# A change to a kernel

A Trainium2 kernel in raw Bass. Each change is traced through the code before it is run; then its result is given, and at the end why.

## The inputs

The reference program's inputs, by name, type and shape:

~~~text
x: float32 [128, 32, 256]
ctx_512: float32 [128, 257, 128]
L0_xattn_Wq: float32 [256, 256]
L0_xattn_bq: float32 [256]
L0_xattn_Wk: float32 [128, 256]
L0_xattn_bk: float32 [256]
L0_xattn_Wv: float32 [128, 256]
L0_xattn_bv: float32 [256]
L0_xattn_Wo: float32 [256, 256]
L0_xattn_bo: float32 [256]
L0_attn_W_qkv: float32 [256, 768]
L0_attn_W_out: float32 [256, 256]
L0_attn_b_out: float32 [256]
L0_ffn_Wr: float32 [8, 256]
L0_ffn_W1: float32 [8, 1024, 256]
L0_ffn_W2: float32 [8, 256, 512]
~~~

## The kernel

This version passes the check below. Parts that the changes do not touch are left out, as marked.

~~~python
from contextlib import ExitStack
import concourse.bass as bass
from concourse import mybir
F32 = mybir.dt.float32
F32R = mybir.dt.float32r
I32 = mybir.dt.int32
U32 = mybir.dt.uint32
ALU = mybir.AluOpType
ACT = mybir.ActivationFunctionType
AX_X = mybir.AxisListType.X
P = 128
Q = 32
D = 256
CD = 128
KV = 257
H = 16
DH = D // H
BT = P // Q
HC = H // 2
KT = 3
KROWS = (P, P, KV - 2 * P)
EPS = 1e-5
E = 8
F = 512
K = 2
DVE_LINKS = 30
POOL_LINKS = 4
def SLOT_TILES(tiles):
    return K * tiles + E
class Chain:
    def __init__(self, eng, sem):
        self.eng, self.sem, self.base, self.n = eng, sem, 0, 0
    def done(self, ins, wait=None):
        self.n += 1
        ins.then_inc(self.sem, 1)
        if wait:
            wait(self.eng, self.sem, self.base + self.n)
        else:
            self.eng.wait_ge(self.sem, self.base + self.n)
def perceiver(nc, x, ctxT, Wq, bq, Wk, bk, Wv, bvT, WoR, bo, Wqkv, Wout, bout, ident_d, hmask_d, cos_d, sin_d,
              causal_d, WrT, W1T, W2T, tri_d, rev_d, tid_d, out):
    TILES = x.shape[1]
    assert TILES % 2 == 0 and TILES >= 6
    xs = nc.dram_tensor("slot_rows", (SLOT_TILES(TILES) * P, D), F32, kind="Internal").ap()
    ys = nc.dram_tensor("slot_outputs", (SLOT_TILES(TILES) * P, D), F32, kind="Internal").ap()
    with ExitStack() as whole:
        def kept(name, shape, dt=F32):
            return whole.enter_context(nc.sbuf_tensor(name, shape, dt))
        X = kept("X", [P, TILES, D])
        ident = kept("ident", [P, P])
# ... lines 51 to 54 left out
def attentions(nc, X, ident, mhalf, xs, x, ctxT, Wq, bq, Wk, bk, Wv, bvT, WoR, bo, Wqkv, Wout, bout, ident_d,
               hmask_d, cos_d, sin_d, causal_d):
    TILES = X.shape[1]
    LAST = TILES - 1
    CW = BT * KV
    with ExitStack() as ctx:
        def sb(name, shape, dt=F32):
            return ctx.enter_context(nc.sbuf_tensor(name, shape, dt))
        def pb(name, shape, dt=F32):
            return ctx.enter_context(nc.psum_tensor(name, shape, dt))
        def sem(name):
            return ctx.enter_context(nc.semaphore(name))
        zeros = sb("zeros", [P, 8, D])
# ... lines 68 to 77 left out
        bo_s = sb("bo_s", [P, D])
        bout_s = sb("bout_s", [P, D])
        hmask = sb("hmask", [P, HC])
        cos_s = sb("cos_s", [P, DH])
        sin_s = sb("sin_s", [P, DH])
        causal = sb("causal", [P, Q])
        neg1 = sb("neg1", [P, P], F32R)
        stat = sb("stat", [P, 2, 6])
        mv = sb("mv", [P, 2, 2])
        rstd = sb("rstd", [P, 2])
        vareps = sb("vareps", [P, 2])
        xn1 = sb("xn1", [P, D])
        xT1 = sb("xT1", [P, 2, P])
        qT = sb("qT", [P, 2, 2, P])
        qblk = sb("qblk", [P, 2, 2, HC, Q])
        kT = sb("kT", [P, 2, 2, KV])
        vS = sb("vS", [P, 2, KT, H, DH + 1])
        mx = sb("mx", [P, 2, 4])
        mdiag = sb("mdiag", [P, 2, 4, P], F32R)
        pT = sb("pT", [P, 2, KT, H * Q])
        rs = sb("rs", [P, BT, 4])
        on = sb("on", [P, BT, 4, DH])
        oT = sb("oT", [64, 4, BT, Q])
        tmp = sb("tmp", [P, D])
        xn2 = sb("xn2", [P, D])
        xT2 = sb("xT2", [P, 2, P])
        rot = sb("rot", [P, 2 * D])
        swp = sb("swp", [P, 2 * D])
        v2 = sb("v2", [P, D])
        qkT = sb("qkT", [P, 4, P])
        qblk2 = sb("qblk2", [P, 2, BT, HC, Q])
        s2 = sb("s2", [P, H, Q])
        m2 = sb("m2", [P, H])
        r2 = sb("r2", [P, H])
        l2 = sb("l2", [P, H])
        pT2 = sb("pT2", [P, H * Q])
        o2 = sb("o2", [P, D])
        o2T = sb("o2T", [P, 2, P])
        psP = [pb(f"psP{i}", [P, 512]) for i in range(2)]
        psA = [pb(f"psA{i}", [P, 512]) for i in range(2)]
        psB = [pb(f"psB{i}", [P, 512]) for i in range(2)]
        psO = pb("psO", [P, 512])
        psX = pb("psX", [P, 512])
        oV = psO[:, 0:BT * 4 * (DH + 1)].rearrange("p (b g d) -> p b g d", b=BT, g=4)
        x_in = [sem("x_in0"), sem("x_in1")]
        w_in = sem("w_in")
        ctx_in = [sem("ctx_in0"), sem("ctx_in1")]
        ones_set = sem("ones_set")
        k_mm = sem("k_mm")
        k_ev = sem("k_ev")
        v_mm = sem("v_mm")
        v_ev = sem("v_ev")
        a_mm = sem("a_mm")
        max_done = sem("max_done")
        d_ready = sem("d_ready")
        sb_mm = sem("sb_mm")
        exp_done = sem("exp_done")
# ... lines 135 to 137 left out
        qblk_ready = sem("qblk_ready")
        var1 = sem("var1")
        var2 = sem("var2")
        rstd1 = sem("rstd1")
        rstd2 = sem("rstd2")
        ln1 = sem("ln1")
        step_mm = sem("step_mm")
        step_ready = sem("step_ready")
# ... lines 146 to 152 left out
        N_W = 16
        def wait_apart(eng, semaphore, value):
            eng.wait_ge(semaphore, value)
            if not isinstance(value, int):
                eng.sem_inc(carried, 1)
        STEPS = ((9, "P0", "P1", 0), (None, 1, None, 2), (None, 3, 4, 5), (None, 6, 7, 8))
        ORDER = [s for row in STEPS for s in row if s is not None]
        def lag(s):
            return 2 if s == 9 else 1
        def steps_of(tau, first, last):
            if first:
                return ["P0", "P1"]
            return [s for s in ORDER if not (last and isinstance(s, str)) and not (
                isinstance(tau, int) and tau == 1 and s == 9)]
        def step_at(tau, b, where, first, last):
            s = STEPS[b][where]
            mine = steps_of(tau, first, last)
# ... lines 170 to 176 left out
        def final_steps():
            n = 15 + (LAST - 2) * 12 + 10
            return [(9, LAST - 1, n)] + [(e, LAST, n + 1 + e) for e in range(10)]
        ALL_STEPS = 15 + (LAST - 2) * 12 + 21
        def ctx_wait(eng, tau, par):
            eng.wait_ge(ctx_in[par], (tau - par) * 8 + 16)
        def over_tiles(eng, body, chain=None, links=0):
            body(0, 0, True, False)
            body(1, 1, False, False)
            start = chain.n if chain else 0
            with eng.Fori(0, (TILES - 4) // 2) as j:
                if chain:
                    chain.base = j * links
                body(2 * j + 2, 0, False, False)
                body(2 * j + 3, 1, False, False)
            if chain:
                assert chain.n - start == links, chain.n - start
                chain.base = ((TILES - 4) // 2 - 1) * links
            body(LAST - 1, 0, False, False)
            body(LAST, 1, False, True)
        block = ctx.enter_context(nc.Block())
        @block.sync
        def _(sp):
            sp.dma_start(X[:, 0:1, :], x[:, 0:1, :]).then_inc(x_in[0], 16)
            for dst, src in ((ident, ident_d), (wq, Wq), (bq_s, bq), (hmask, hmask_d), (wk, Wk), (wv, Wv),
                             (bk_s, bk)):
                sp.dma_start(dst[:], src).then_inc(w_in, 16)
            def load_ctx(tau, par):
                sp.dma_start(cT[:, par, :], ctxT[:, bass.ds(tau * CW, CW)]).then_inc(ctx_in[par], 16)
            load_ctx(0, 0)
            load_ctx(1, 1)
            sp.dma_start(X[:, 1:TILES, :], x[:, 1:TILES, :]).then_inc(x_in[1], 16)
            for dst, src in ((wo, WoR), (bv_s, bvT), (bo_s, bo), (wqkv, Wqkv), (cos_s, cos_d), (sin_s, sin_d),
                             (causal, causal_d), (wout, Wout), (bout_s, bout)):
                sp.dma_start(dst[:], src).then_inc(w_in, 16)
            with sp.Fori(0, (TILES - 2) // 2) as j:
                sp.wait_ge(v_mm, 16 * j + 8)
                load_ctx(2 * j + 2, 0)
                sp.wait_ge(v_mm, 16 * j + 16)
                load_ctx(2 * j + 3, 1)
            sp.wait_ge(ones_set, 3)
            for r in range(0, SLOT_TILES(TILES), 8):
                n = min(8, SLOT_TILES(TILES) - r)
                sp.dma_start(xs[r * P:(r + n) * P, :].rearrange("(p r) d -> p r d", p=P),
                             zeros[:, 0:n, :]).then_inc(x_out, 16)
            sp.wait_ge(x_out, 16 * (-(-SLOT_TILES(TILES) // 8)))
        @block.gpsimd
        def _(pool):
            chain = Chain(pool, pool_chain)
            chain.done(pool.memset(mhalf[:], -0.5))
            pool.wait_ge(w_in, 16 * N_W)
            def inv_std(k, tau, var, done):
                wait_apart(pool, var, tau + 1)
                chain.done(pool.tensor_scalar(vareps[:, k:k + 1], mv[:, k, 1:2], EPS, None, ALU.add))
                pool.tensor_tensor(rstd[:, k:k + 1], vareps[:, k:k + 1], mhalf[:], ALU.pow).then_inc(done, 1)
            def spread_q(tau, par, b):
                g = 4 * tau + b
                pool.wait_ge(q_ready, tau + 1)
                if not (isinstance(tau, int) and g < 2):
                    pool.wait_ge(sb_mm, 3 * (g - 1))
                src = qT[:, par, :, b * Q:(b + 1) * Q]
                pool.tensor_tensor(qblk[:, b % 2], src.unsqueeze(2).to_broadcast([P, 2, HC, Q]),
                                   hmask[:].unsqueeze(1).unsqueeze(3).to_broadcast([P, 2, HC, Q]),
                                   ALU.mult).then_inc(qblk_ready, 1)
            def spread_q2(n):
                pool.wait_ge(tr_copied, n)
                for c in range(2):
                    src = qkT[:, c, :].rearrange("p (b q) -> p b q", b=BT)
                    ins = pool.tensor_tensor(qblk2[:, c], src.unsqueeze(2).to_broadcast([P, BT, HC, Q]),
                                             hmask[:].unsqueeze(1).unsqueeze(3).to_broadcast([P, BT, HC, Q]),
                                             ALU.mult)
                ins.then_inc(step_ready, 1)
            def body(tau, par, first, last):
                for b in range(BT):
                    if b == 2 and not first:
                        spread_q2(tau)
                    if b < 3:
                        spread_q(tau, par, b + 1)
                    elif not last:
                        spread_q(tau + 1, 1 - par, 0)
                    if b == 0 and not first:
                        inv_std(1, tau - 1, var2, rstd2)
                    if b == 1 and not (last or isinstance(tau, int) and tau + 2 > LAST):
                        inv_std(0, tau + 2, var1, rstd1)
            inv_std(0, 0, var1, rstd1)
            inv_std(0, 1, var1, rstd1)
            spread_q(0, 0, 0)
            over_tiles(pool, body, chain, POOL_LINKS)
            inv_std(1, LAST, var2, rstd2)
            spread_q2(LAST + 1)
        @block.scalar
        def _(act):
            act.wait_ge(w_in, 16 * N_W)
            def step_copy(dst, src, n, sem2=None):
                act.wait_ge(step_mm, n + 1)
                ins = act.activation(dst, src, ACT.Identity)
                ins.then_inc(sem2 or step_ready, 1)
            def x2v(t):
                return psX[:, 0:2 * P].rearrange("p (c n) -> p c n", c=2)
            def keys(g, par_g, first=False):
                for c in range(2):
                    act.wait_ge(k_mm, 2 * g + c + 1)
                    if not first:
                        act.wait_ge(sb_mm, 3 * (g - 1))
                    act.activation(kT[:, par_g, c, :], psP[c][:, 0:KV], ACT.Identity,
                                   bias=bk_s[:, c:c + 1]).then_inc(k_ev, 1)
            def exps(g, par_g, first=False):
                for t in range(KT):
                    r = KROWS[t]
                    act.wait_ge(sb_mm, 3 * g + t + 1)
                    if not first:
                        act.wait_ge(pv_mm, g - 1)
                    act.activation(pT[0:r, par_g, t, :], psB[(3 * par_g + t) % 2][0:r, :],
                                   ACT.Exp).then_inc(exp_done, 1)
            def slot(tau, b, where, first, last):
                at = step_at(tau, b, where, first, last)
                if not at:
                    return
                s, n = at
                if s == "P0":
                    step_copy(xT1[:], x2v(0), n)
                elif s != "P1":
                    epi(tau - lag(s), s, n)
            def epi(tau, e, n):
                if e == 2:
                    step_copy(xT2[:], x2v(0), n)
                elif e == 4:
                    step_copy(v2[:], psX[:, 0:D], n)
                elif e == 5:
                    step_copy(qkT[:], psX[:, :].rearrange("p (c n) -> p c n", c=4), n, tr_copied)
                elif e == 6:
                    act.wait_ge(sub_done, tau + 1)
                    act.activation(s2[:], s2[:], ACT.Exp, scale=DH ** -0.5).then_inc(exp2_done, 1)
                elif e == 7:
                    step_copy(o2[:], psX[:, 0:D], n)
                elif e == 8:
                    step_copy(o2T[:], x2v(0), n)
            def body(tau, par, first, last):
                for b in range(BT):
                    g = 4 * tau + b
                    slot(tau, b, 0, first, last)
                    if not (last and b == 3):
                        keys(g + 1, (b + 1) % 2, first=first and b == 0)
                    slot(tau, b, 1, first, last)
                    slot(tau, b, 2, first, last)
                    exps(g, b % 2, first=first and b < 2)
                    slot(tau, b, 3, first, last)
# ... lines 324 to 326 left out
            for e, tau, n in final_steps():
                epi(tau, e, n)
        @block.vector
        def _(dve):
            chain = Chain(dve, dve_chain)
            dve.memset(neg1[:].bitcast(F32), -1.0).then_inc(ones_set, 1)
            dve.memset(vS[:, :, :, :, DH:DH + 1], 1.0).then_inc(ones_set, 1)
            dve.memset(zeros[:], 0.0).then_inc(ones_set, 1)
            dve.wait_ge(x_in[0], 16)
            def norm(k, tau, src, dst, var, rdy, done):
                chain.done(dve.bn_stats(stat[:, k], src), wait_apart)
                dve.bn_aggr(mv[:, k], stat[:, k]).then_inc(var, 1)
                dve.wait_ge(var, tau + 1)
                dve.wait_ge(rdy, tau + 1)
                dve.tensor_scalar(dst, src, mv[:, k, 0:1], rstd[:, k:k + 1], ALU.subtract, ALU.mult).then_inc(done, 1)
            def xi(tau):
                return X[:, bass.ds(tau, 1), :].rearrange("p a d -> p (a d)")
            def query(tau, par, n, first):
                dve.wait_ge(step_mm, n + 1)
                if not first:
                    dve.wait_ge(qblk_ready, 4 * (tau - 1))
                chain.done(dve.tensor_tensor(qT[:, par], psX[:, 0:2 * P].rearrange("p (c n) -> p c n", c=2),
                                             bq_s[:].unsqueeze(2).to_broadcast([P, 2, P]), ALU.add))
                chain.done(dve.tensor_scalar(qT[:, par], qT[:, par], DH ** -0.5, None, ALU.mult))
                dve.sem_inc(q_ready, 1)
                dve.sem_inc(step_ready, 1)
            def values(g, par_g, first=False):
                dve.wait_ge(v_mm, 2 * g + 1)
                if not first:
                    dve.wait_ge(pv_mm, g - 1)
                dve.tensor_copy(vS[:, par_g, 0:2, :, 0:DH],
                                psP[0][:, :].rearrange("p (t h d) -> p t h d", t=2, h=H)).then_inc(v_ev, 1)
                dve.wait_ge(v_mm, 2 * g + 2)
                dve.tensor_copy(vS[0:1, par_g, 2, :, 0:DH],
                                psP[1][0:1, 0:D].rearrange("p (h d) -> p h d", h=H)).then_inc(v_ev, 1)
            def maxima(g, par_g, first=False):
                for a in range(4):
                    dve.wait_ge(a_mm, 4 * g + a + 1)
                    dve.reduce_max(mx[:, par_g, a:a + 1], psA[a % 2][:, 0:KV], AX_X).then_inc(max_done, 1)
                dve.wait_ge(max_done, 4 * g + 4)
                if not first:
                    dve.wait_ge(sb_mm, 3 * (g - 1))
                dve.tensor_tensor(mdiag[:, par_g], ident[:].unsqueeze(1).to_broadcast([P, 4, P]),
                                  mx[:, par_g].unsqueeze(2).to_broadcast([P, 4, P]),
                                  ALU.mult).then_inc(d_ready, 1)
            def norm_o(tau):
                dve.wait_ge(pv_mm, 4 * tau + 4)
                chain.done(dve.reciprocal(rs[:], oV[:, :, :, DH]))
                dve.tensor_tensor(on[:], oV[:, :, :, 0:DH], rs[:].unsqueeze(3).to_broadcast([P, BT, 4, DH]),
                                  ALU.mult).then_inc(on_ready, 1)
            def epi(tau, e, n):
                if e == 0:
                    dve.wait_ge(step_mm, n + 1)
                    dve.tensor_tensor(oT[:].rearrange("p c b q -> p b c q"),
                                      psX[0:64, :].rearrange("p (b c q) -> p b c q", b=BT, c=4),
                                      bv_s[:].unsqueeze(1).unsqueeze(3).to_broadcast([64, BT, 4, Q]),
                                      ALU.add).then_inc(step_ready, 1)
                elif e == 1:
                    dve.wait_ge(step_mm, n + 1)
                    chain.done(dve.tensor_tensor(tmp[:], psX[:, 0:D], bo_s[:], ALU.add))
                    chain.done(dve.tensor_tensor(xi(tau), xi(tau), tmp[:], ALU.add), wait_apart)
                    norm(1, tau, xi(tau), xn2[:], var2, rstd2, step_ready)
                elif e == 3:
                    dve.wait_ge(step_mm, n + 1)
                    ps = psX[:, :].rearrange("p (h f e) -> p h f e", f=DH // 2, e=2)
                    sv = swp[:].rearrange("p (h f e) -> p h f e", f=DH // 2, e=2)
                    sn = sin_s[:].rearrange("p (f e) -> p f e", e=2)
                    for e2 in range(2):
                        dve.tensor_tensor(sv[:, :, :, e2], ps[:, :, :, 1 - e2],
                                          sn[:, :, e2].unsqueeze(1).to_broadcast([P, 2 * H, DH // 2]), ALU.mult)
                    chain.done(dve.tensor_tensor(rot[:].rearrange("p (h d) -> p h d", d=DH),
                                                 psX[:, :].rearrange("p (h d) -> p h d", d=DH),
                                                 cos_s[:].unsqueeze(1).to_broadcast([P, 2 * H, DH]), ALU.mult))
                    dve.tensor_tensor(rot[:], rot[:], swp[:], ALU.add).then_inc(step_ready, 1)
                elif e == 6:
                    dve.wait_ge(step_mm, n + 1)
                    chain.done(dve.transpose(s2[:].rearrange("p h k -> p (h k)"), psX[:, :]))
                    chain.done(dve.tensor_tensor(s2[:], s2[:], causal[:].unsqueeze(1).to_broadcast([P, H, Q]), ALU.add))
                    chain.done(dve.reduce_max(m2[:], s2[:], AX_X))
                    dve.tensor_tensor(s2[:], s2[:], m2[:].unsqueeze(2).to_broadcast([P, H, Q]),
                                      ALU.subtract).then_inc(sub_done, 1)
                    dve.wait_ge(exp2_done, tau + 1)
                    chain.done(dve.reduce_sum(l2[:], s2[:], AX_X))
                    chain.done(dve.reciprocal(r2[:], l2[:]))
                    chain.done(dve.tensor_tensor(s2[:], s2[:], r2[:].unsqueeze(2).to_broadcast([P, H, Q]), ALU.mult))
                    dve.transpose(pT2[:], s2[:].rearrange("p h k -> p (h k)")).then_inc(step_ready, 1)
                elif e == 9:
                    dve.wait_ge(step_mm, n + 1)
                    chain.done(dve.tensor_tensor(tmp[:], psX[:, 0:D], bout_s[:], ALU.add))
                    dve.tensor_tensor(xi(tau), xi(tau), tmp[:], ALU.add).then_inc(step_ready, 1)
            def slot(tau, par, b, where, first, last):
                at = step_at(tau, b, where, first, last)
                if not at:
                    return
                s, n = at
                if s == "P1":
                    query(tau + 1, 1 - par, n, first)
                elif s != "P0":
                    epi(tau - lag(s), s, n)
            def body(tau, par, first, last):
                for b in range(BT):
                    g = 4 * tau + b
                    maxima(g, b % 2, first=first and b < 2)
                    slot(tau, par, b, 0, first, last)
                    if b == 0 and not first:
                        norm_o(tau - 1)
                    slot(tau, par, b, 1, first, last)
                    if not (last and b == 3):
                        values(g + 1, (b + 1) % 2, first=first and b == 0)
                    slot(tau, par, b, 2, first, last)
                    if b == 2 and not (isinstance(tau, int) and tau + 2 > LAST):
                        norm(0, tau + 2, xi(tau + 2), xn1[:], var1, rstd1, ln1)
                    slot(tau, par, b, 3, first, last)
            norm(0, 0, X[:, 0, :], xn1[:], var1, rstd1, ln1)
            dve.wait_ge(x_in[1], 16)
            query(0, 0, 1, True)
            norm(0, 1, X[:, 1, :], xn1[:], var1, rstd1, ln1)
            values(0, 0, first=True)
            over_tiles(dve, body, chain, DVE_LINKS)
            norm_o(LAST)
            for e, tau, n in final_steps():
                epi(tau, e, n)
        @block.tensor
        def _(pe):
            pe.wait_ge(ones_set, 2)
            pe.wait_ge(w_in, 16 * N_W)
            def keys(tau, par, b, first=False):
                g = 4 * tau + b
                if b == 0:
                    ctx_wait(pe, tau, par)
                for c in range(2):
                    if not first:
                        pe.wait_ge(v_ev, 2 * g - 1 + c)
                    pe.matmul(psP[c][:, 0:KV], wk[:, c * P:(c + 1) * P], cT[:, par, b * KV:(b + 1) * KV],
                              start=True, stop=True).then_inc(k_mm, 1)
            def values(tau, par, b):
                g = 4 * tau + b
                pe.wait_ge(k_ev, 2 * g + 1)
                for t in range(2):
                    mm = pe.matmul(psP[0][:, t * D:(t + 1) * D], cT[:, par, b * KV + t * P:b * KV + (t + 1) * P],
                                   wv[:], start=True, stop=True)
                mm.then_inc(v_mm, 1)
                pe.wait_ge(k_ev, 2 * g + 2)
                pe.matmul(psP[1][0:1, 0:D], cT[:, par, b * KV + 2 * P:(b + 1) * KV], wv[:],
                          start=True, stop=True).then_inc(v_mm, 1)
            def score_rows(g, par_g, first=False):
                pe.wait_ge(qblk_ready, g + 1)
                pe.wait_ge(k_ev, 2 * g + 2)
                for a in range(4):
                    if not (first and a < 2):
                        pe.wait_ge(max_done, 4 * g + a - 1)
                    pe.matmul(psA[a % 2][:, 0:KV], qblk[:, par_g, a // 2, 4 * (a % 2):4 * (a % 2) + 4, :],
                              kT[:, par_g, a // 2, :], start=True, stop=True).then_inc(a_mm, 1)
            def score_cols(g, par_g, first=False):
                pe.wait_ge(d_ready, g + 1)
                for t in range(KT):
                    r = KROWS[t]
                    bank = psB[(3 * par_g + t) % 2]
                    if not (first and t < 2):
                        pe.wait_ge(exp_done, 3 * g + t - 1)
                    pe.matmul(bank[:, :], neg1[:], mdiag[:, par_g], start=True, stop=False, skip_group_check=True)
                    for c in range(2):
                        mm = pe.matmul(bank[0:r, c * 256:(c + 1) * 256], kT[:, par_g, c, t * P:t * P + r],
                                       qblk[:, par_g, c], start=False, stop=True, skip_group_check=True)
                    mm.then_inc(sb_mm, 1)
            def weigh(g, par_g, b, tau, first_tile):
                pe.wait_ge(v_ev, 2 * g + 2)
                if b == 0 and not first_tile:
# ... lines 495 to 504 left out
            def transposes(src, n, m=P):
                for i in range(n):
                    mm = pe.transpose(psX[0:m, i * P:(i + 1) * P], src(i), ident[:])
                mm.then_inc(step_mm, 1)
            def p_step(tau, k, n):
                if k == 0:
                    pe.wait_ge(ln1, tau + 1)
                    if n is not None:
                        pe.wait_ge(step_ready, n)
                    transposes(lambda i: xn1[:, i * P:(i + 1) * P], 2)
                else:
                    pe.wait_ge(step_ready, n)
                    for m in range(2):
                        for c in range(2):
                            mm = pe.matmul(psX[:, m * P:(m + 1) * P], wq[:, c, m * P:(m + 1) * P], xT1[:, c, :],
                                           start=(c == 0), stop=(c == 1))
                    mm.then_inc(step_mm, 1)
            def epi(tau, e, n):
                if e in (0, 7):
                    wait_apart(pe, step_ready, n)
                else:
                    pe.wait_ge(step_ready, n)
                if e == 0:
                    wait_apart(pe, on_ready, tau + 1)
                    transposes(lambda b: on[:, b].rearrange("p g d -> p (g d)"), BT, 64)
                elif e == 1:
                    for c in range(4):
                        mm = pe.matmul(psX[:, 0:D], oT[:, c], wo[:, c, :], start=(c == 0), stop=(c == 3))
                    mm.then_inc(step_mm, 1)
                elif e == 2:
                    transposes(lambda i: xn2[:, i * P:(i + 1) * P], 2)
                elif e in (3, 4):
                    w = 2 * D if e == 3 else D
                    o = 0 if e == 3 else 2 * D
                    for c in range(2):
                        mm = pe.matmul(psX[:, 0:w], xT2[:, c, :], wqkv[:, c, o:o + w], start=(c == 0), stop=(c == 1))
                    mm.then_inc(step_mm, 1)
                elif e == 5:
                    transposes(lambda i: rot[:, i * P:(i + 1) * P], 4)
                elif e == 6:
                    for b in range(BT):
                        for c in range(2):
                            mm = pe.matmul(psX[b * Q:(b + 1) * Q, c * 256:(c + 1) * 256],
                                           qkT[:, 2 + c, b * Q:(b + 1) * Q], qblk2[:, c, b], start=(c == 0), stop=True,
                                           skip_group_check=True)
                    mm.then_inc(step_mm, 1)
                elif e == 7:
                    for h in range(H):
                        for b in range(BT):
                            s = slice(b * Q, (b + 1) * Q)
                            mm = pe.matmul(psX[s, h * DH:(h + 1) * DH], pT2[s, h * Q:(h + 1) * Q],
                                           v2[s, h * DH:(h + 1) * DH], start=(h == 0), stop=True,
                                           skip_group_check=True)
                    mm.then_inc(step_mm, 1)
                elif e == 8:
                    transposes(lambda i: o2[:, i * P:(i + 1) * P], 2)
                elif e == 9:
                    for c in range(2):
                        mm = pe.matmul(psX[:, 0:D], o2T[:, c, :], wout[:, c, :], start=(c == 0), stop=(c == 1))
                    mm.then_inc(step_mm, 1)
            def slot(tau, b, where, first, last):
                at = step_at(tau, b, where, first, last)
                if not at:
                    return
                s, n = at
                if isinstance(s, str):
                    p_step(tau + 1, int(s[1]), n)
                else:
                    epi(tau - lag(s), s, n)
            def body(tau, par, first, last):
                for b in range(BT):
                    g = 4 * tau + b
                    score_rows(g, b % 2, first=first and b == 0)
                    slot(tau, b, 0, first, last)
                    if not (last and b == 3):
                        if b < 3:
                            keys(tau, par, b + 1)
                        else:
                            keys(tau + 1, 1 - par, 0)
                    slot(tau, b, 1, first, last)
                    if b > 0:
                        weigh(g - 1, (b - 1) % 2, b - 1, tau, first)
                    elif not first:
                        weigh(g - 1, 1, 3, tau - 1, False)
                    if b < 3:
                        values(tau, par, b + 1)
                    elif not last:
                        values(tau + 1, 1 - par, 0)
                    slot(tau, b, 2, first, last)
                    score_cols(g, b % 2, first=first and b == 0)
                    slot(tau, b, 3, first, last)
# ... lines 596 to 603 left out
def experts(nc, X, ident, mhalf, xs, ys, WrT, W1T, W2T, tri_d, rev_d, tid_d, out):
    TILES = X.shape[1]
    NS = SLOT_TILES(TILES)
    FC = F // P
    GS = min(8, TILES // 2)
    with ExitStack() as ctx:
        def sb(name, shape, dt=F32):
            return ctx.enter_context(nc.sbuf_tensor(name, shape, dt))
        def pb(name, shape, dt=F32):
            return ctx.enter_context(nc.psum_tensor(name, shape, dt))
        def sem(name):
            return ctx.enter_context(nc.semaphore(name))
        XN = sb("XN", [P, TILES, D])
# ... lines 617 to 636 left out
        first = sb("first", [P, K, TILES])
# ... lines 638 to 651 left out
        pos = sb("pos", [P, K, TILES], U32)
# ... lines 653 to 669 left out
        w_in = sem("w_in2")
        ones_set = sem("ones_set2")
# ... lines 672 to 703 left out
        @block.sync
        def _(sp):
            for dst, src in ((wr, WrT), (tri, tri_d), (rev, rev_d), (tid, tid_d)):
                sp.dma_start(dst[:], src).then_inc(r_in, 16)
            for e in range(E):
                sp.dma_start(w1[:, e], W1T[:, e]).then_inc(w_in, 16)
                sp.dma_start(w2[:, e], W2T[:, e]).then_inc(w_in, 16)
            sp.wait_ge(scattered, 16 * K * TILES)
            def load(t, par):
                sp.dma_start(xrow[:, par], xs[bass.ds(t * P, P), :]).then_inc(xrow_in[par], 16)
            def store(t, par):
                sp.wait_ge(y_ready, t + 1)
                sp.dma_start(ys[bass.ds(t * P, P), :], yrow[:, par]).then_inc(y_out[par], 16)
            load(0, 0)
            load(1, 1)
            sp.wait_ge(tx_mm, 1)
            load(2, 0)
            sp.wait_ge(tx_mm, 2)
            load(3, 1)
            store(0, 0)
            with sp.Fori(0, NS // 2 - 2) as j:
                for par in range(2):
                    sp.wait_ge(tx_mm, 2 * j + par + 3)
                    load(2 * j + par + 4, par)
                    store(2 * j + par + 1, 1 - par)
            for t in range(NS - 3, NS):
                store(t, t % 2)
            with sp.Fori(0, TILES // GS) as j:
                for s in range(GS):
                    sp.wait_ge(summed, GS * j + s + 1)
                    sp.dma_start(out[bass.ds((GS * j + s) * P, P), :], picked[:, s, 0, :]).then_inc(row_out[s], 16)
            for s in range(GS):
                sp.wait_ge(row_out[s], 16 * (TILES // GS))
        @block.gpsimd
        def _(pool):
            chain = Chain(pool, pool_chain)
            pool.wait_ge(var3_ready, 1)
            chain.done(pool.tensor_scalar(ve3[:], var3[:], EPS, None, ALU.add))
            pool.tensor_tensor(rstd3[:], ve3[:], mhalf[:].to_broadcast([P, TILES]), ALU.pow).then_inc(rstd_ready, 1)
            with pool.Fori(0, TILES // 2) as j:
                for par in range(2):
                    pool.wait_ge(xb_ready, 2 * j + par + 1)
                    pool.tensor_copy(XN[:, bass.ds(2 * j + par, 1), :].rearrange("p a d -> p (a d)"),
                                     xb[:, par]).then_inc(kept_xn, 1)
            pool.wait_ge(kept_xn, TILES)
            pool.wait_ge(pos_ready, 1)
            for i in range(TILES):
                for k in range(K):
                    pool.indirect_dma_start(xs, bass.IndirectOffsetOnAxis(ap=pos[:, k, i:i + 1], axis=0),
                                            XN[:, i, :], None).then_inc(scattered, 16)
            for par in range(2):
                pool.wait_ge(y_out[par], 16 * (NS // 2))
            for i in range(TILES):
                s = i % GS
                if i >= GS:
                    pool.wait_ge(row_out[s], 16 * (i // GS))
                for k in range(K):
                    pool.indirect_dma_start(picked[:, s, k, :], None, ys,
                                            bass.IndirectOffsetOnAxis(ap=pos[:, k, i:i + 1], axis=0)
                                            ).then_inc(picked_in[s], 16)
        @block.scalar
        def _(act):
            with act.Fori(0, TILES // 2) as j:
                for par in range(2):
                    act.wait_ge(xb_mm, 2 * j + par + 1)
                    act.activation(xbT[:, par], psT[:, 0:D].rearrange("p (c n) -> p c n", c=2),
                                   ACT.Identity).then_inc(xbT_ready, 1)
            act.wait_ge(gap_ready, 1)
            act.activation(egap[:], gap[:], ACT.Exp).then_inc(exp_ready, 1)
            def rows(t, par, head):
                act.wait_ge(tx_mm, t + 1)
                if not head:
                    act.wait_ge(h_mm, 2 * (t - 1))
                act.activation(xsT[:, par], psT[:, 0:D].rearrange("p (c n) -> p c n", c=2),
                               ACT.Identity).then_inc(xT_ready, 1)
            def silu(t, par, head):
                act.wait_ge(h_mm, 2 * t + 1)
                if not head:
                    act.wait_ge(act_ready, t - 1)
                act.activation(sg[:, par], psG[par][:, :], ACT.Silu).then_inc(silu_done, 1)
            def hidden(t, par, head):
                act.wait_ge(at_mm, t + 1)
                if not head:
                    act.wait_ge(y_mm, t - 1)
                act.activation(aT[:, par], psAT[:, :].rearrange("p (c n) -> p c n", c=FC),
                               ACT.Identity).then_inc(aT_ready, 1)
            def body(t, par, first, last):
                if not last:
                    rows(t + 1, 1 - par, first)
                if not first:
                    hidden(t - 1, 1 - par, False)
                silu(t, par, False)
            rows(0, 0, True)
            rows(1, 1, True)
            silu(0, 0, True)
            rows(2, 0, False)
            hidden(0, 0, True)
            silu(1, 1, True)
            rows(3, 1, False)
            hidden(1, 1, True)
            silu(2, 0, False)
            with act.Fori(0, (NS - 4) // 2) as j:
                body(2 * j + 3, 1, False, False)
                body(2 * j + 4, 0, False, False)
            body(NS - 1, 1, False, True)
            hidden(NS - 1, 1, False)
        @block.vector
        def _(dve):
# ... lines 812 to 827 left out
            def norm(i, par, head):
                if not head:
                    dve.wait_ge(xb_mm, i - 1)
                    dve.wait_ge(kept_xn, i - 1)
                dve.tensor_scalar(xb[:, par], X[:, bass.ds(i, 1), :].rearrange("p a d -> p (a d)"),
                                  mean3[:, bass.ds(i, 1)],
                                  rstd3[:, bass.ds(i, 1)], ALU.subtract, ALU.mult).then_inc(xb_ready, 1)
            norm(0, 0, True)
            norm(1, 1, True)
# ... lines 837 to 855 left out
            dve.tensor_tensor(gap[:], top[:, 1], top[:, 0], ALU.subtract).then_inc(gap_ready, 1)
            dve.tensor_tensor(both[:], hot[:, 0], hot[:, 1], ALU.add).then_inc(both_ready, 1)
            dve.wait_ge(exp_ready, 1)
            chain.done(dve.tensor_scalar(gap[:], egap[:], 1.0, None, ALU.add))
# ... lines 860 to 885 left out
            for k in range(K):
                chain.done(dve.tensor_tensor(eq[:], hot[:, k], posE[:], ALU.mult))
                chain.done(dve.reduce_sum(posf[:, k], eq[:], AX_X))
            dve.tensor_copy(pos[:], posf[:]).then_inc(pos_ready, 1)
            chain.done(dve.tensor_tensor(past[:], tid[:].unsqueeze(2).to_broadcast([1, NS, E]),
                                         escan[0:1, b].unsqueeze(1).to_broadcast([1, NS, E]), ALU.is_ge))
            chain.done(dve.reduce_sum(tef[:], past[:], AX_X))
            dve.tensor_scalar(te[:], tef[:], float(E - 1), None, ALU.min).then_inc(te_ready, 1)
            def gate(t, par, head):
                dve.wait_ge(silu_done, t + 1)
                dve.wait_ge(h_mm, 2 * t + 2)
                if not head:
                    dve.wait_ge(at_mm, t - 1)
                dve.tensor_tensor(am[:, par], psV[par][:, :], sg[:, par], ALU.mult).then_inc(act_ready, 1)
            def result(t, par, j1, head):
                dve.wait_ge(y_mm, t + 1)
                if not head:
                    dve.wait_ge(y_out[par], j1)
                dve.tensor_copy(yrow[:, par], psY[:, 0:D]).then_inc(y_ready, 1)
# ... lines 905 to 918 left out
            with dve.Fori(0, TILES // GS) as j:
                chain.n, chain.base = 0, links + GS * j
                for s in range(GS):
# ... lines 922 to 926 left out
                    dve.scalar_tensor_tensor(acc, picked[:, s, 1, :], wgt[:, 1, bass.ds(i, 1)], acc, ALU.mult,
                                             ALU.add).then_inc(summed, 1)
        @block.tensor
        def _(pe):
            pe.wait_ge(r_in, 16 * 4)
            pe.wait_ge(ones_set, 1)
            def rowsT(i, par, head):
                pe.wait_ge(xb_ready, i + 1)
                if not head:
                    pe.wait_ge(xbT_ready, i)
                for c in range(2):
                    mm = pe.transpose(psT[:, c * P:(c + 1) * P], xb[:, par, c * P:(c + 1) * P], ident[:])
                mm.then_inc(xb_mm, 1)
            def logits(i, par):
                pe.wait_ge(xbT_ready, i + 1)
                for c in range(2):
                    mm = pe.matmul(psL[:, bass.ds(i * E, E)], xbT[:, par, c, :], wr[:, c, :], start=(c == 0),
                                   stop=(c == 1))
                mm.then_inc(lg_mm, 1)
# ... lines 946 to 957 left out
            pe.wait_ge(te_ready, 1)
            pe.wait_ge(w_in, 16 * 2 * E)
            def rows(t, par, j1, head):
                pe.wait_ge(xrow_in[par], j1)
                if not head:
                    pe.wait_ge(xT_ready, t)
                for c in range(2):
                    mm = pe.transpose(psT[:, c * P:(c + 1) * P], xrow[:, par, c * P:(c + 1) * P], ident[:])
                mm.then_inc(tx_mm, 1)
# ... lines 967 to 990 left out
            def expert(t):
                return pe.value_load(te[0:1, bass.ds(t, 1)], min_val=0, max_val=E - 1)
# ... lines 993 to 1015 left out
def kernel(x, ctx_512, L0_xattn_Wq, L0_xattn_bq, L0_xattn_Wk, L0_xattn_bk, L0_xattn_Wv, L0_xattn_bv, L0_xattn_Wo,
# ... lines 1017 to 1021 left out
    B = x.shape[0]
    tiles = B * Q // P
    def rows(w):
        return np.asarray(w).reshape(-1, P, w.shape[-1]).transpose(1, 0, 2)
    def spread(b):
        return np.broadcast_to(np.asarray(b), (P, D))
    pos = np.arange(P) % Q
# ... lines 1029 to 1031 left out
    arrays = {
# ... lines 1033 to 1043 left out
        "Wout": rows(L0_attn_W_out),
        "bout": spread(L0_attn_b_out),
        "ident": np.eye(P, dtype=np.float32),
        "hmask": (np.arange(P)[:, None] // DH == np.arange(HC)[None]).astype(np.float32),
        "cos": np.stack([cos, cos], -1).reshape(P, DH),
        "sin": np.stack([-sin, sin], -1).reshape(P, DH),
        "causal": np.where(np.arange(Q)[None] <= pos[:, None], 0, -1e9 * DH ** 0.5).astype(np.float32),
        "WrT": np.asarray(L0_ffn_Wr).T.reshape(2, P, E).transpose(1, 0, 2),
        "W1T": np.asarray(L0_ffn_W1).transpose(2, 0, 1).reshape(2, P, E, 2 * F).transpose(1, 2, 0, 3),
        "W2T": np.asarray(L0_ffn_W2).transpose(2, 0, 1).reshape(F // P, P, E, D).transpose(1, 2, 0, 3),
        "tri": np.triu(np.ones((P, P), np.float32), 1),
        "rev": np.broadcast_to(E - np.arange(E, dtype=np.float32), (P, E)),
        "tid": np.arange(SLOT_TILES(tiles), dtype=np.float32)[None],
# ... lines 1057 to 1059 left out
    args = [nc.dram_tensor(k, v.shape, mybir.dt.from_np(v.dtype), kind="ExternalInput").ap()
            for k, v in arrays.items()]
    out = nc.dram_tensor("out", (tiles * P, D), F32, kind="ExternalOutput").ap()
# ... lines 1063 to 1066 left out
~~~

## The check

Each version is built for the chip and then run in the instruction-level simulator with its race detector on. The run must end, and the outputs must be finite and agree with the reference within bounds. A version can fail by a data race, a semaphore race, a deadlock, NaN or inf, wrong values, a read of memory that it has not written, or a refusal by the build. The simulator fills memory that was never written with NaN and refuses most reads of bytes that still belong to an earlier tile. The race detector takes semaphore waits and drains, with what follows from them, as order. Queue order serves between TensorE's matmuls and transposes, except in the row-tile case below; on another engine it does not order a compute instruction's write after an earlier compute instruction's read, whatever the distance. It also counts as data races, when nothing orders them, two engines on one PSUM bank and 32-partition quadrant, reads included; two matmuls from different row tiles of one tiling mode into one bank and quadrant; and two Pool instructions in which different Q7 cores both read or both write the same 16 partitions, the cores being counted from each operand's start partition. A wait on an engine's compute instruction covers its earlier compute instructions. Most reads of SBUF or PSUM bytes last written under another tensor's name are refused, padding included.

## Change 1, to the kernel above

~~~diff
--- before.py
+++ after.py
@@ -23,7 +23,7 @@
 E = 8
 F = 512
 K = 2
-DVE_LINKS = 30
+DVE_LINKS = 24
 POOL_LINKS = 4
 def SLOT_TILES(tiles):
     return K * tiles + E
@@ -81,6 +81,8 @@
         cos_s = sb("cos_s", [P, DH])
         sin_s = sb("sin_s", [P, DH])
         causal = sb("causal", [P, Q])
+        causal_r = sb("causal_r", [P, Q], F32R)
+        ident_r = sb("ident_r", [P, P], F32R)
         neg1 = sb("neg1", [P, P], F32R)
         stat = sb("stat", [P, 2, 6])
         mv = sb("mv", [P, 2, 2])
@@ -90,7 +92,9 @@
         xT1 = sb("xT1", [P, 2, P])
         qT = sb("qT", [P, 2, 2, P])
         qblk = sb("qblk", [P, 2, 2, HC, Q])
+        qblk_r = sb("qblk_r", [P, 2, 2, HC, Q], F32R)
         kT = sb("kT", [P, 2, 2, KV])
+        kT_r = sb("kT_r", [P, 2, 2, KV + 1], F32R)
         vS = sb("vS", [P, 2, KT, H, DH + 1])
         mx = sb("mx", [P, 2, 4])
         mdiag = sb("mdiag", [P, 2, 4, P], F32R)
@@ -103,13 +107,12 @@
         xT2 = sb("xT2", [P, 2, P])
         rot = sb("rot", [P, 2 * D])
         swp = sb("swp", [P, 2 * D])
-        v2 = sb("v2", [P, D])
+        v2 = sb("v2", [P, H, DH + 1])
         qkT = sb("qkT", [P, 4, P])
         qblk2 = sb("qblk2", [P, 2, BT, HC, Q])
         s2 = sb("s2", [P, H, Q])
         m2 = sb("m2", [P, H])
         r2 = sb("r2", [P, H])
-        l2 = sb("l2", [P, H])
         pT2 = sb("pT2", [P, H * Q])
         o2 = sb("o2", [P, D])
         o2T = sb("o2T", [P, 2, P])
@@ -123,8 +126,12 @@
         w_in = sem("w_in")
         ctx_in = [sem("ctx_in0"), sem("ctx_in1")]
         ones_set = sem("ones_set")
+        zeros_set = sem("zeros_set")
+        mask_ready = sem("mask_ready")
         k_mm = sem("k_mm")
         k_ev = sem("k_ev")
+        kr_ready = sem("kr_ready")
+        qr_ready = sem("qr_ready")
         v_mm = sem("v_mm")
         v_ev = sem("v_ev")
         a_mm = sem("a_mm")
@@ -214,7 +221,7 @@
                 load_ctx(2 * j + 2, 0)
                 sp.wait_ge(v_mm, 16 * j + 16)
                 load_ctx(2 * j + 3, 1)
-            sp.wait_ge(ones_set, 3)
+            sp.wait_ge(zeros_set, 1)
             for r in range(0, SLOT_TILES(TILES), 8):
                 n = min(8, SLOT_TILES(TILES) - r)
                 sp.dma_start(xs[r * P:(r + n) * P, :].rearrange("(p r) d -> p r d", p=P),
@@ -248,12 +255,12 @@
                 ins.then_inc(step_ready, 1)
             def body(tau, par, first, last):
                 for b in range(BT):
-                    if b == 2 and not first:
-                        spread_q2(tau)
                     if b < 3:
                         spread_q(tau, par, b + 1)
                     elif not last:
                         spread_q(tau + 1, 1 - par, 0)
+                    if b == 2 and not first:
+                        spread_q2(tau)
                     if b == 0 and not first:
                         inv_std(1, tau - 1, var2, rstd2)
                     if b == 1 and not (last or isinstance(tau, int) and tau + 2 > LAST):
@@ -280,6 +287,10 @@
                         act.wait_ge(sb_mm, 3 * (g - 1))
                     act.activation(kT[:, par_g, c, :], psP[c][:, 0:KV], ACT.Identity,
                                    bias=bk_s[:, c:c + 1]).then_inc(k_ev, 1)
+                act.wait_ge(k_ev, 2 * g + 2)
+                if not first:
+                    act.wait_ge(a_mm, 4 * (g - 1))
+                act.activation(kT_r[:, par_g, :, 0:KV], kT[:, par_g], ACT.Identity).then_inc(kr_ready, 1)
             def exps(g, par_g, first=False):
                 for t in range(KT):
                     r = KROWS[t]
@@ -301,14 +312,12 @@
                 if e == 2:
                     step_copy(xT2[:], x2v(0), n)
                 elif e == 4:
-                    step_copy(v2[:], psX[:, 0:D], n)
+                    step_copy(v2[:, :, 0:DH], psX[:, 0:D].rearrange("p (h d) -> p h d", h=H), n)
                 elif e == 5:
                     step_copy(qkT[:], psX[:, :].rearrange("p (c n) -> p c n", c=4), n, tr_copied)
                 elif e == 6:
                     act.wait_ge(sub_done, tau + 1)
                     act.activation(s2[:], s2[:], ACT.Exp, scale=DH ** -0.5).then_inc(exp2_done, 1)
-                elif e == 7:
-                    step_copy(o2[:], psX[:, 0:D], n)
                 elif e == 8:
                     step_copy(o2T[:], x2v(0), n)
             def body(tau, par, first, last):
@@ -330,8 +339,10 @@
         def _(dve):
             chain = Chain(dve, dve_chain)
             dve.memset(neg1[:].bitcast(F32), -1.0).then_inc(ones_set, 1)
+            dve.memset(kT_r[:].bitcast(F32)[:, :, :, KV:KV + 1], 0.0).then_inc(ones_set, 1)
             dve.memset(vS[:, :, :, :, DH:DH + 1], 1.0).then_inc(ones_set, 1)
-            dve.memset(zeros[:], 0.0).then_inc(ones_set, 1)
+            dve.memset(v2[:, :, DH:DH + 1], 1.0).then_inc(ones_set, 1)
+            dve.memset(zeros[:], 0.0).then_inc(zeros_set, 1)
             dve.wait_ge(x_in[0], 16)
             def norm(k, tau, src, dst, var, rdy, done):
                 chain.done(dve.bn_stats(stat[:, k], src), wait_apart)
@@ -359,6 +370,9 @@
                 dve.wait_ge(v_mm, 2 * g + 2)
                 dve.tensor_copy(vS[0:1, par_g, 2, :, 0:DH],
                                 psP[1][0:1, 0:D].rearrange("p (h d) -> p h d", h=H)).then_inc(v_ev, 1)
+            def round_q(g, par_g):
+                dve.wait_ge(qblk_ready, g + 1)
+                dve.tensor_copy(qblk_r[:, par_g], qblk[:, par_g]).then_inc(qr_ready, 1)
             def maxima(g, par_g, first=False):
                 for a in range(4):
                     dve.wait_ge(a_mm, 4 * g + a + 1)
@@ -401,15 +415,17 @@
                 elif e == 6:
                     dve.wait_ge(step_mm, n + 1)
                     chain.done(dve.transpose(s2[:].rearrange("p h k -> p (h k)"), psX[:, :]))
-                    chain.done(dve.tensor_tensor(s2[:], s2[:], causal[:].unsqueeze(1).to_broadcast([P, H, Q]), ALU.add))
                     chain.done(dve.reduce_max(m2[:], s2[:], AX_X))
                     dve.tensor_tensor(s2[:], s2[:], m2[:].unsqueeze(2).to_broadcast([P, H, Q]),
                                       ALU.subtract).then_inc(sub_done, 1)
                     dve.wait_ge(exp2_done, tau + 1)
-                    chain.done(dve.reduce_sum(l2[:], s2[:], AX_X))
-                    chain.done(dve.reciprocal(r2[:], l2[:]))
-                    chain.done(dve.tensor_tensor(s2[:], s2[:], r2[:].unsqueeze(2).to_broadcast([P, H, Q]), ALU.mult))
                     dve.transpose(pT2[:], s2[:].rearrange("p h k -> p (h k)")).then_inc(step_ready, 1)
+                elif e == 7:
+                    dve.wait_ge(step_mm, n + 1)
+                    ov = psX[:, 0:H * (DH + 1)].rearrange("p (h d) -> p h d", h=H)
+                    chain.done(dve.reciprocal(r2[:], ov[:, :, DH]))
+                    dve.tensor_tensor(o2[:].rearrange("p (h d) -> p h d", h=H), ov[:, :, 0:DH],
+                                      r2[:].unsqueeze(2).to_broadcast([P, H, DH]), ALU.mult).then_inc(step_ready, 1)
                 elif e == 9:
                     dve.wait_ge(step_mm, n + 1)
                     chain.done(dve.tensor_tensor(tmp[:], psX[:, 0:D], bout_s[:], ALU.add))
@@ -434,21 +450,27 @@
                     if not (last and b == 3):
                         values(g + 1, (b + 1) % 2, first=first and b == 0)
                     slot(tau, par, b, 2, first, last)
+                    if not (last and b == 3):
+                        round_q(g + 1, (b + 1) % 2)
                     if b == 2 and not (isinstance(tau, int) and tau + 2 > LAST):
                         norm(0, tau + 2, xi(tau + 2), xn1[:], var1, rstd1, ln1)
                     slot(tau, par, b, 3, first, last)
+            dve.tensor_copy(causal_r[:], causal[:]).then_inc(mask_ready, 1)
+            dve.tensor_copy(ident_r[:], ident[:]).then_inc(mask_ready, 1)
             norm(0, 0, X[:, 0, :], xn1[:], var1, rstd1, ln1)
             dve.wait_ge(x_in[1], 16)
             query(0, 0, 1, True)
             norm(0, 1, X[:, 1, :], xn1[:], var1, rstd1, ln1)
             values(0, 0, first=True)
+            round_q(0, 0)
             over_tiles(dve, body, chain, DVE_LINKS)
             norm_o(LAST)
             for e, tau, n in final_steps():
                 epi(tau, e, n)
         @block.tensor
         def _(pe):
-            pe.wait_ge(ones_set, 2)
+            pe.wait_ge(ones_set, 4)
+            pe.wait_ge(mask_ready, 2)
             pe.wait_ge(w_in, 16 * N_W)
             def keys(tau, par, b, first=False):
                 g = 4 * tau + b
@@ -470,15 +492,16 @@
                 pe.matmul(psP[1][0:1, 0:D], cT[:, par, b * KV + 2 * P:(b + 1) * KV], wv[:],
                           start=True, stop=True).then_inc(v_mm, 1)
             def score_rows(g, par_g, first=False):
-                pe.wait_ge(qblk_ready, g + 1)
-                pe.wait_ge(k_ev, 2 * g + 2)
+                pe.wait_ge(qr_ready, g + 1)
+                pe.wait_ge(kr_ready, g + 1)
                 for a in range(4):
                     if not (first and a < 2):
                         pe.wait_ge(max_done, 4 * g + a - 1)
-                    pe.matmul(psA[a % 2][:, 0:KV], qblk[:, par_g, a // 2, 4 * (a % 2):4 * (a % 2) + 4, :],
-                              kT[:, par_g, a // 2, :], start=True, stop=True).then_inc(a_mm, 1)
+                    pe.matmul(psA[a % 2][:, 0:KV + 1], qblk_r[:, par_g, a // 2, 4 * (a % 2):4 * (a % 2) + 4, :],
+                              kT_r[:, par_g, a // 2, :], start=True, stop=True).then_inc(a_mm, 1)
             def score_cols(g, par_g, first=False):
                 pe.wait_ge(d_ready, g + 1)
+                pe.wait_ge(k_ev, 2 * g + 2)
                 for t in range(KT):
                     r = KROWS[t]
                     bank = psB[(3 * par_g + t) % 2]
@@ -542,18 +565,20 @@
                 elif e == 5:
                     transposes(lambda i: rot[:, i * P:(i + 1) * P], 4)
                 elif e == 6:
+                    pe.matmul(psX[:, :], ident_r[:], causal_r[:].unsqueeze(1).to_broadcast([P, H, Q]),
+                              start=True, stop=False, skip_group_check=True)
                     for b in range(BT):
                         for c in range(2):
                             mm = pe.matmul(psX[b * Q:(b + 1) * Q, c * 256:(c + 1) * 256],
-                                           qkT[:, 2 + c, b * Q:(b + 1) * Q], qblk2[:, c, b], start=(c == 0), stop=True,
+                                           qkT[:, 2 + c, b * Q:(b + 1) * Q], qblk2[:, c, b], start=False, stop=True,
                                            skip_group_check=True)
                     mm.then_inc(step_mm, 1)
                 elif e == 7:
                     for h in range(H):
                         for b in range(BT):
                             s = slice(b * Q, (b + 1) * Q)
-                            mm = pe.matmul(psX[s, h * DH:(h + 1) * DH], pT2[s, h * Q:(h + 1) * Q],
-                                           v2[s, h * DH:(h + 1) * DH], start=(h == 0), stop=True,
+                            mm = pe.matmul(psX[s, h * (DH + 1):(h + 1) * (DH + 1)], pT2[s, h * Q:(h + 1) * Q],
+                                           v2[s, h, :], start=(h == 0), stop=True,
                                            skip_group_check=True)
                     mm.then_inc(step_mm, 1)
                 elif e == 8:
@@ -1047,7 +1072,7 @@
         "hmask": (np.arange(P)[:, None] // DH == np.arange(HC)[None]).astype(np.float32),
         "cos": np.stack([cos, cos], -1).reshape(P, DH),
         "sin": np.stack([-sin, sin], -1).reshape(P, DH),
-        "causal": np.where(np.arange(Q)[None] <= pos[:, None], 0, -1e9 * DH ** 0.5).astype(np.float32),
+        "causal": np.where(np.arange(Q)[None] >= pos[:, None], 0, -1e9 * DH ** 0.5).astype(np.float32),
         "WrT": np.asarray(L0_ffn_Wr).T.reshape(2, P, E).transpose(1, 0, 2),
         "W1T": np.asarray(L0_ffn_W1).transpose(2, 0, 1).reshape(2, P, E, 2 * F).transpose(1, 2, 0, 3),
         "W2T": np.asarray(L0_ffn_W2).transpose(2, 0, 1).reshape(F // P, P, E, D).transpose(1, 2, 0, 3),
~~~

### Trace

1. Diff in order.
- `DVE_LINKS` goes from 30 to 24.
- New SBUF: `causal_r`, `ident_r`, `qblk_r`, `kT_r` (F32R, 258 wide). `v2` becomes [P, 16, 17]; `l2` goes.
- New semaphores: `zeros_set`, `mask_ready`, `kr_ready`, `qr_ready`. Sync waits on `zeros_set`.
- Pool: `spread_q2` moves after `spread_q` in the b == 2 trip.
- Scalar: `keys` also copies kT to `kT_r`; e 4 writes 16 columns per head of `v2`; e 7 leaves.
- Vector: two more memsets, `round_q`, a shorter e 6, a new e 7, and two mask copies before the first `norm`.
- Tensor: waits of 4 and 2 at the start, F32R score rows of 258 columns, a mask matmul in e 6, 17 columns per head in e 7.
- Host: the causal comparison is flipped.

2. Chain count. In e 6 the links for the causal add, `reduce_sum`, `reciprocal` and the multiply go: 4 per tile. The new e 7 adds one. The net is -3 per tile, -6 per two-tile trip, and 30 - 6 = 24. The assertion holds.

3. Start semaphores. `ones_set` gets four increments, all on Vector: neg1, the `kT_r` pad, `vS`, `v2`. Tensor waits for 4. `zeros_set` gets one and Sync waits for 1. `mask_ready` gets two and Tensor waits for 2. No value can be met by a different mix of increments.

4. `kT_r`. Columns 0:257 are written by Scalar and column 257 by the Vector memset under the same name, before Tensor starts. The write for g waits `a_mm >= 4(g-1)`. That is all of `score_rows(g-2)`, the last reader of that half. The copy's own input is covered by `k_ev >= 2g+2`. The output is 258 x 4 = 1032 bytes, inside one 2 KiB bank. `maxima` reads only 0:257.

5. `qblk_r` reuse. Could `round_q(g+1)` overwrite what `score_rows(g-1)` reads? Vector has just run `maxima(g)`, which waits `a_mm >= 4g+4`, so those reads have ended. Pool's rewrite of `qblk` for g waits `sb_mm >= 3(g-1)`. Those matmuls follow `score_rows(g-2)`, which waited `qr_ready >= g-1`, so Vector's read of the older `qblk` is also ordered.

6. Mask copies: who writes `causal` and `ident` before Vector reads them? The writers are Sync DMAs with `.then_inc(w_in, 16)`. `causal` is in the second list, after both context loads and the large X load. The vector block up to the copy is printed without a gap: memsets, `dve.wait_ge(x_in[0], 16)`, definitions, then `dve.tensor_copy(causal_r[:], causal[:]).then_inc(mask_ready, 1)`. The only wait is on `x_in[0]`, which belongs to the X tile 0 DMA. Nothing on Vector waits for `w_in`.

7. Can that order arrive another way? Tensor, Pool and Scalar each wait `16 * N_W`, but Vector has waited on none of them at this point. Previously `ident` was first read in `maxima`, after `a_mm` from Tensor, and `causal` in e 6, after `step_mm`; both inherited Tensor's wait. The new copies come before any such wait. Sharing the issuing queue with the X DMA gives nothing: that DMA is issued before the loads of `causal` and `ident`, and the Trainium skill's DMA page says completion is not FIFO per issuing engine and that only the full semaphore count means all data landed. Both copies are unordered against DMA writes. The read of `causal` would probably also see unwritten bytes, since its DMA sits behind larger loads.

8. Waits of the new `round_q` against Pool, tile 0. Pool issues `spread_q(0,0,0)` (`qblk_ready` 1). In b=0 it issues `spread_q(..,1)` (2), and in b=1 `spread_q(..,2)` (3). Still in b=1, `inv_std(0, 2, var1, rstd1)` waits `var1 >= 3`. Only after that does b=2 give `qblk_ready` 4. Vector's b=2 trip calls `round_q(3, 1)`, which waits `qblk_ready >= 4`, and only then `norm(0, 2, ...)`, which raises `var1` from 2 to 3. Pool waits for Vector's norm and Vector waits for Pool's spread. No third engine increments either semaphore in the printed lines. This is a cycle on every schedule, if the run reaches it.

9. Pool's reorder. `spread_q(tau, par, 3)` needs `sb_mm >= 12 tau + 6`, that is `score_cols(4 tau + 1)`, which needs nothing from `spread_q2`. `spread_q2` needs `tr_copied` from e 5 at the end of b=2, and feeds e 6 in b=3. The move itself closes; the cycle of step 8 comes from the `inv_std` in b=1.

10. e 6. The mask matmul has `start=True` over 128 partitions and 512 columns, exactly one bank. The following eight use `start=False`, and every column has its bit set, so they add. Before Vector's transpose the partitions are keys and the columns queries, so zero where query >= key position is the right flipped mask. An unnormalised exp is at most 1, and no row is fully masked.

11. e 7. The `v2` ones column is written by memset, and Scalar writes only 0:DH. Output is 16 x 17 = 272 columns, in one bank. The diagonal blocks go to different quadrants. Column 16 of each head holds the sum, `reciprocal` is chained before the multiply, and each instruction has one PSUM tensor input. `step_ready` still gets one increment. `step_at` is partly left out; the step's place in `STEPS` is unchanged.

12. Ranking. Two faults stand. The missing `w_in` order is met at the first copies, before the first norm, on every schedule. The Vector and Pool cycle is met later, in b=2 of tile 0. The race detector should therefore speak first, with a data race between the `causal` (or `ident`) DMA and Vector's copy. A hang is the next likeliest report, and a NaN or unwritten read from the same copy is possible.

Verdict before the run: it fails with a data race (chance of passing: 2 in 100).

### Result

The version read memory that it had not written, or went out of bounds.

~~~text
RuntimeError: Attempt to read data for sbuf tensor causal (id: 25) accessed memory that's uninitialized
~~~

## Trying a fix

Steps 6 and 7 found it: the unwritten `causal` in the message is the input of the `causal_r` copy, and the `ident` copy shares the slip. Vector needs `w_in >= 16 * N_W` first. Step 8's cycle also stands, so `norm` must precede `round_q`.

~~~diff
--- before.py
+++ after.py
@@ -451,9 +451,10 @@
                         values(g + 1, (b + 1) % 2, first=first and b == 0)
                     slot(tau, par, b, 2, first, last)
+                    if b == 2 and not (isinstance(tau, int) and tau + 2 > LAST):
+                        norm(0, tau + 2, xi(tau + 2), xn1[:], var1, rstd1, ln1)
                     if not (last and b == 3):
                         round_q(g + 1, (b + 1) % 2)
-                    if b == 2 and not (isinstance(tau, int) and tau + 2 > LAST):
-                        norm(0, tau + 2, xi(tau + 2), xn1[:], var1, rstd1, ln1)
                     slot(tau, par, b, 3, first, last)
+            dve.wait_ge(w_in, 16 * N_W)
             dve.tensor_copy(causal_r[:], causal[:]).then_inc(mask_ready, 1)
             dve.tensor_copy(ident_r[:], ident[:]).then_inc(mask_ready, 1)
~~~

All 16 `w_in` loads are issued by Sync before it waits on any engine, so the new wait ends and covers both copies. With `norm` first, `var1` reaches 3 and releases Pool to raise `qblk_ready` to 4. `round_q` has no chain link, so `DVE_LINKS` stays 24. `maxima(g)` still guards the reuse of `qblk_r`. The remaining risk is a hidden fault in the F32R paths or in left-out lines; it looks moderate. Chance of passing: 85 in 100.

The patched version passed the check.

The pass confirms that both patched hunks together satisfy the check; the patched version was not run on a chip. The `w_in` wait cures the unordered copies. It gives up a small overlap: `bn_stats` and `bn_aggr` of Vector's first `norm` now also stand behind all 16 loads. The closing `tensor_scalar` of that `norm` already did, because it waits for `rstd1` from Pool, which waits for `16 * N_W` first. The swap of `norm` and `round_q` undoes none of the change. No run tested it alone, and none reached step 8's cycle without it, so that hunk rests on the recount.

## Why change 1 failed

The deciding rule is in the Trainium skill's DMA page: data is known to have landed only at the full semaphore count, and here that count is shared by 7 + 9 loads. Before the change Vector first read both constants behind `a_mm` or `step_mm`, which Tensor raises only after its own `16 * N_W` wait.

A chip would be harmed too: `causal_r` could take stale bytes (not run).

The trace in hindsight. Steps 6 and 7 found the cause; step 12 picked the wrong report. It said "The race detector should therefore speak first", though step 7 had just noted that the read "would probably also see unwritten bytes". The Sync list supports that note: `causal` is the seventh entry of the second list, behind `load_ctx(0, 0)`, `load_ctx(1, 1)` and the large X load, while Vector goes on once the small first X DMA is in. An uninitialized read was the better verdict.

Step 8's cycle recounts correctly, but the failing run stopped before it. The patched version lacks it, because `norm(0, tau + 2, ...)` now raises `var1` before `round_q(g + 1, ...)` waits for Pool. Step 2 rechecks too: -3 links per tile and `DVE_LINKS` 24.

To carry over. When a change adds an early read of a DMA-loaded constant on an engine that used to inherit its load wait from another engine, find the wait that orders the read after the load: the engine's own, or one on an engine that had itself waited for the load. If neither precedes the read and the load is queued behind many others, an uninitialized read can come rather than a race report.
